# A change to a kernel

A Trainium2 kernel in Tile for eight cores. Each change is traced through the code before it is run; then its result is given, and at the end why.

## The inputs

From the reference program:

~~~python
kernel_name = 'mk_adj_resnorm_d2_adj_r2_6adcec'
_drawn_inputs = setup_float32
def setup_float32(seed: int=0):
    np.random.seed(seed)
    _w = jnp.asarray
    def _rec_inputs():
        import jax
        import jax.numpy as jnp
        _gk = jax.random.key(0)
        x = -0.0002928 + 1 * jax.random.normal(jax.random.fold_in(_gk, 1), (8192, 128), jnp.float32)
        _a = jax.random.bernoulli(jax.random.fold_in(_gk, 2), 0.000488281, (8192, 8192))
        _a = jnp.logical_or(_a, jnp.eye(8192, dtype=bool))
        _af = _a.astype(jnp.float32)
        _af = _af * jax.random.uniform(jax.random.fold_in(_gk, 3), (8192, 8192), jnp.float32, 0.05, 6.10351e-05)
        adj = _af
        return (x, adj)
    x, adj = _rec_inputs()
    def _L0_gnn_setup():
        import jax, jax.numpy as jnp
        import numpy as np
        N_NODES = 8192
        D_FEAT = 128
        key = jax.random.key(0)
        k1, k2, k3, k4 = jax.random.split(key, 4)
        X = jax.random.normal(k1, (N_NODES, D_FEAT), dtype=jnp.float32)
        A_hat = jax.random.uniform(k2, (N_NODES, N_NODES), dtype=jnp.float32) / N_NODES
        w = jax.random.uniform(k3, (N_NODES,), dtype=jnp.float32)
        W_agg = jax.random.normal(k4, (D_FEAT, D_FEAT), dtype=jnp.float32) / np.sqrt(D_FEAT)
        return {'X': X, 'A_hat': A_hat, 'w': w, 'W_agg': W_agg}
    _L0_gnn_all = _L0_gnn_setup()
    _L0_gnn_in = {k: v for k, v in _L0_gnn_all.items() if k in ('w', 'W_agg')}
    del _L0_gnn_all
    def _L1_gnn_setup():
        import jax, jax.numpy as jnp
        import numpy as np
        N = 8192
        F_IN = 128
        F_OUT = 128
        EPS = 0.0001
        key = jax.random.key(0)
        k1, k2, k3 = jax.random.split(key, 3)
        features = jax.random.normal(k1, (N, F_IN), dtype=jnp.float32)
        adj = jax.random.uniform(k2, (N, N), dtype=jnp.float32)
        limit = float(np.sqrt(6.0 / (F_IN + F_OUT)))
        weight = jax.random.uniform(k3, (F_IN, F_OUT), dtype=jnp.float32, minval=-limit, maxval=limit)
        return {'features': features, 'adj': adj, 'weight': weight}
    _L1_gnn_all = _L1_gnn_setup()
    _L1_gnn_in = {k: v for k, v in _L1_gnn_all.items() if k in ('weight',)}
    del _L1_gnn_all
    return {'x': x, 'adj': adj, 'L0_gnn_w': _L0_gnn_in['w'], 'L0_gnn_W_agg': _L0_gnn_in['W_agg'], 'L1_gnn_weight': _L1_gnn_in['weight']}
def setup_float32(seed=0):
    import zlib
    import numpy as np
    out = dict(_drawn_inputs(seed))
    spreads = {}
    factors = {}
    for name, (base, spread) in spreads.items():
        noise = np.random.default_rng([zlib.crc32(name.encode()), seed]).standard_normal(out[name].shape)
        drawn = base * np.exp(spread * noise) if base else spread * noise
        out[name] = jnp.asarray(drawn.astype(out[name].dtype))
    for name, factor in factors.items():
        out[name] = (out[name] * factor).astype(out[name].dtype)
    return out
def setup_inputs():
    return {k: jnp.asarray(v).astype(jnp.bfloat16) for k, v in setup_float32(0).items()}
~~~

## The kernel

This version passes the check below.

~~~python
from contextlib import ExitStack
import concourse.bass as bass
from concourse import mybir
from concourse.libnrt import PhysicalAddress, get_dma_mask_from_physical, logical_to_physical_core_id
F32 = mybir.dt.float32
BF16 = mybir.dt.bfloat16
ACTF = mybir.ActivationFunctionType
ALU = mybir.AluOpType
ENG = mybir.EngineType
NB = 4
NK = 8
NR = 8
P = 128
NSTAGE = 7
SPLIT = 48
XG = ((0, 2), (2, 5), (5, 8))
NG = len(XG)
NF = 2
ARRIVED = 3 * 16 + 4 * 8
def input_shard_spec():
    return {
        "adj": (("core_a", "core_b", "hbm"), None),
        "x": (("core_a", "core_b", "hbm"), None),
        "L0_gnn_w": (("core_a", "core_b", "hbm"),),
    }
class Plan:
    def __init__(self, ahead):
        self.tasks = {}
        self.ahead = ahead
    def add(self, name, eng, dur, deps=(), prio=0, lat=0.0, emit=None):
        self.tasks[name] = dict(eng=eng, dur=dur, deps=list(deps), prio=prio, lat=lat, emit=emit, n=len(self.tasks))
    def order(self):
        done, start, free = {}, {}, {}
        left = dict(self.tasks)
        while left:
            best = {}
            for name, t in left.items():
                if any(d not in done for d in t["deps"]):
                    continue
                ready = max([done[d] for d in t["deps"]], default=0.0)
                if t["eng"] == "dma" and t["prio"] and next(n for n in left if left[n]["eng"] == "dma" and left[n]["prio"]) != name:
                    continue
                best.setdefault(t["eng"], []).append((ready, name))
            pick = None
            for eng, c in best.items():
                f = free.get(eng, 0.0)
                s = max(f, min(r for r, _ in c))
                seen = s
                if eng in self.ahead:
                    urgent = [(left[n]["prio"], max(f, r)) for r, n in c if left[n]["prio"] <= 0 and r <= s + self.ahead[eng]]
                    if urgent:
                        seen = s = min(urgent)[1]
                    else:
                        seen = s + self.ahead[eng]
                name = min((n for r, n in c if r <= s), key=lambda n: (left[n]["prio"], left[n]["n"]))
                if pick is None or (seen, left[name]["n"]) < pick[:2]:
                    pick = (seen, left[name]["n"], name, s)
            name, s = pick[2:]
            t = left.pop(name)
            start[name] = s
            free[t["eng"]] = s + t["dur"]
            done[name] = s + t["dur"] + t["lat"]
        return sorted(start, key=lambda n: (start[n], self.tasks[n]["n"])), start
def kernel(tc, ins, outs):
    nc = tc.nc
    x, adj, wv, W0, W1 = (ins[k] for k in ("x", "adj", "L0_gnn_w", "L0_gnn_W_agg", "L1_gnn_weight"))
    out = outs[0]
    x_k = x[:, :].rearrange("(p e) d -> p (e d)", p=P, e=NK)
    w_k = wv[:].rearrange("(p e) -> p e", p=P, e=NK)
    a_k = adj[:, :].rearrange("(qq ii e) (r q c) -> e qq q ii r c", qq=4, ii=32, e=NK, r=NR, q=4, c=256)
    o_k = out[:, :].rearrange("(r p e) d -> p r e d", r=NR, p=P, e=NK)
    with ExitStack() as es:
        const = es.enter_context(tc.tile_pool(name="const", bufs=1))
        stage = es.enter_context(tc.tile_pool(name="stage", bufs=NSTAGE))
        work = es.enter_context(tc.tile_pool(name="work", bufs=2))
        ps0 = es.enter_context(tc.tile_pool(name="ps0", bufs=2, space=bass.MemoryType.PSUM))
        ps1 = es.enter_context(tc.tile_pool(name="ps1", bufs=1, space=bass.MemoryType.PSUM))
        psw = es.enter_context(tc.tile_pool(name="psw", bufs=2, space=bass.MemoryType.PSUM))
        Xs = const.tile([P, NR, NK, P], BF16, name="Xs")
        Xf = Xs[:].rearrange("p r e d -> p (r e d)")
        X1 = const.tile([P, NK, NR, P], BF16, name="X1")
        At = [const.tile([P, 32, 2, 4, 32], F32, name=f"At{b}") for b in range(NB)]
        w0 = const.tile([P, P], BF16, name="w0")
        w1 = const.tile([P, P], BF16, name="w1")
        w1l = const.tile([P, P], BF16, name="w1l")
        w1e = const.tile([P, P + 1], BF16, name="w1e")
        xo = const.tile([P, NK, P], BF16, name="xo")
        wl = const.tile([P, NK], BF16, name="wl")
        sg = const.tile([P, NK], F32, name="sg")
        sc = const.tile([P, NK], F32, name="sc")
        sel = const.tile([P, 1], F32, name="sel")
        eps = const.tile([P, 1], F32, name="eps")
        dmy = const.tile([P, 1], F32, name="dmy")
        wrm = const.tile([P, 4 * P], BF16, name="wrm")
        x1o = const.tile([P, NK, P], BF16, name="x1o")
        snd = [const.tile([P, P], BF16, name=f"snd{k}") for k in range(NK)]
        ones = const.tile([P, P], F32, name="ones")
        part = const.tile([P, 2, 4], F32, name="part")
        rows = const.tile([P, 4, 32], F32, name="rows")
        diag = const.tile([P, 32], F32, name="diag")
        inv = const.tile([P, P], F32, name="inv")
        xe = const.tile([P, P], F32, name="xe")
        hc = const.tile([P, P], BF16, name="hc")
        osd = [const.tile([P, 2, P], BF16, name=f"osd{b}") for b in range(NB)]
        yp = [const.tile([P, P], BF16, name=f"yp{n}") for n in range(2)]
        acc1 = [ps1.tile([P, 2, P], F32, name=f"acc1_{k}") for k in range(NB)]
        nc.vector.memset(eps[:], 1e-5)
        nc.vector.memset(wrm[:], 0.0)
        nc.gpsimd.memset(ones[:], 1.0)
        for y in yp:
            nc.gpsimd.memset(y[:], 1.0)
        for k in range(NK):
            nc.gpsimd.memset(snd[k][:, P - 1:P], 1.0)
        nc.gpsimd.iota(sel[:], pattern=[[0, 1]], base=-(P - 1), channel_multiplier=1, allow_small_or_imprecise_dtypes=True)
        cc = es.enter_context(tc.collective(
            replica_groups=[list(range(8))], shared_outs=[X1[:], Xs[:]], sems=2 * NK + 1 + NG))
        es.enter_context(tc.manual_schedule(engines={ENG.PE, ENG.DVE, ENG.Activation, ENG.Pool}))
        def consts():
            nc.scalar.activation(sg[:], wl[:], ACTF.Sigmoid)
            nc.scalar.activation(dmy[:], eps[:], ACTF.Abs_reciprocal_sqrt)
            nc.vector.tensor_scalar(sc[:], sg[:], -1.0, 2.0, op0=ALU.mult, op1=ALU.add)
        def late_consts():
            nc.gpsimd.dma_start(out=w1[:], in_=W1[:, :])
            nc.gpsimd.dma_start(out=w1l[:], in_=W1[P - 1:P, :].broadcast_to([P, P]))
            nc.gpsimd.tensor_sub(w1e[:, :P], w1[:], w1l[:])
            nc.gpsimd.tensor_scalar(w1e[:, P:], sel[:], 0.0, None, op0=ALU.is_equal)
            nc.gpsimd.iota(rows[:], pattern=[[-32, 4], [-1, 32]], base=0, channel_multiplier=1, allow_small_or_imprecise_dtypes=True)
            nc.gpsimd.tensor_scalar(rows[:], rows[:], 0.0, None, op0=ALU.is_equal)
            nc.gpsimd.tensor_add(rows[:, :2], rows[:, :2], rows[:, 2:])
            nc.gpsimd.tensor_add(diag[:], rows[:, 0], rows[:, 1])
        def moving(b):
            return At[b][:].rearrange("p t c a i -> p t (c a i)").bitcast(BF16).rearrange("p t (i two) -> p t i two", two=2)
        T = {}
        def everywhere(sends):
            for arm in tc.SwitchCoreId([ENG.Pool]):
                me = arm.logical % NR
                for slot, src, sem in sends:
                    sides = {}
                    for r in range(NR):
                        phys = logical_to_physical_core_id(arm.logical - me + r, arm.node_id_4)
                        pa = PhysicalAddress.from_phys(phys, node_id=arm.node_id_4)
                        mask = get_dma_mask_from_physical(arm.pa.phys, phys)
                        sides.setdefault(mask, []).append(bass.Dst(slot(me)) if r == me else bass.Dst(
                            slot(me), rid=pa.rid, pnc=pa.pnc, write_sem=sem.sem))
                    for mask in sorted(sides):
                        cc.remote_dma_fused([bass.RemoteDMATransfer(
                            srcs=[bass.Src(src)], dsts=sides[mask], dma_engine_mask=mask)])
        def gather_x():
            xf = xo[:].rearrange("p e d -> p (e d)")
            nc.sync.dma_start(out=xf, in_=x_k)
            everywhere([(lambda me, e0=e0, e1=e1: Xf[:, (me * NK + e0) * P:(me * NK + e1) * P],
                         xf[:, e0 * P:e1 * P], cc.sems[2 * NK + 1 + g]) for g, (e0, e1) in enumerate(XG)])
            for g, (e0, e1) in enumerate(XG):
                cc.wait_inc(cc.sems[2 * NK + 1 + g], ARRIVED, acquire=[Xs[:, :, e0:e1]])
            nc.gpsimd.dma_start(out=wl[:], in_=w_k)
            nc.gpsimd.dma_start(out=w0[:], in_=W0[:, :])
        def load_a(k, qq):
            st = T["st", k, qq] = stage.tile([P, NR, 256], BF16, name="st")
            for q in range(4):
                nc.sync.dma_start(out=st[32 * q:32 * q + 32], in_=a_k[k, qq, q])
        def transpose(k, qq, h):
            nc.vector.transpose(
                At[k // 2][:, 16 * h:16 * h + 16, k % 2, qq].rearrange("p (r b) i -> p r b i", b=NB),
                T["st", k, qq][:, 4 * h:4 * h + 4].rearrange("p r c -> p (r c)").bitcast(F32).rearrange(
                    "p (r jj b) -> p r b jj", r=4, b=NB))
        def l0(k, h, steps):
            if ("acc", k) not in T:
                T["acc", k] = ps0.tile([P, 8, 64], F32, name="acc0")
            acc = T["acc", k]
            Ab = moving(k // 2)
            c0 = (k % 2) * P + 64 * h
            for r, e in steps:
                nc.tensor.matmul(acc[:, h], Xs[:, r, e], Ab[:, r * 4 + e // 2, c0:c0 + 64, e % 2],
                                 start=(r == 0 and e == 0 and h == 0),
                                 stop=(r == NR - 1 and e == NK - 1), skip_group_check=True)
        def copy0(k):
            y = T["y", k] = work.tile([P, P], BF16, name="y0")
            nc.scalar.copy(y[:], T["acc", k][:, 0:2].rearrange("p h i -> p (h i)"))
        def mmz0(k):
            z = T["z", k] = psw.tile([P, 4 * P], F32, name="z")
            nc.tensor.matmul(z[:, :P], T["y", k][:], w0[:], start=True, stop=True)
        def relu0(k):
            t = T["t", k] = work.tile([P, P], F32, name="t0")
            nc.scalar.activation(t[:], T["z", k][:, :P], ACTF.Relu, scale=sg[:, k:k + 1])
        def stats(h, key, p0=0, p1=P):
            tag = str(key[0])
            st = work.tile([P, 6], F32, name=f"bs{tag}")
            mv = work.tile([P, 2], F32, name=f"mv{tag}")
            nc.vector.bn_stats(st[p0:p1], h[p0:p1])
            nc.vector.bn_aggr(mv[p0:p1], st[p0:p1])
            T[key] = [h, mv]
        def root(key, p0=0, p1=P):
            rs = work.tile([P, 1], F32, name=f"rs{key[0]}")
            nc.scalar.activation(rs[p0:p1], T[key][1][p0:p1, 1:2], ACTF.Abs_reciprocal_sqrt, bias=eps[p0:p1])
            T[key].append(rs)
        def normal(eng, dst, w, key, p0=0, p1=P):
            h, mv, rs = T[key]
            eng.tensor_scalar(dst, h[p0:p1, :w], mv[p0:p1, 0:1], rs[p0:p1], op0=ALU.subtract, op1=ALU.mult)
        def ln0(k):
            h_ = work.tile([P, P], F32, name="h0")
            nc.vector.scalar_tensor_tensor(h_[:], xo[:, k], sc[:, k:k + 1], T["t", k][:], op0=ALU.mult, op1=ALU.add)
            stats(h_, (0, k))
        def exch(k):
            h_, mv, rs = T[0, k]
            if k < NF:
                everywhere([(lambda me: X1[:, k, me], snd[k][:], cc.sems[k])])
                inc = ARRIVED
            else:
                inc = cc.remote_dma_broadcast_einops(X1[:, k], snd[k][:], remote_sem=cc.sems[k], repeat="R p d -> S p R d")
            nc.gpsimd.tensor_scalar(x1o[:, k], h_[:], mv[:, 0:1], rs[:], op0=ALU.subtract, op1=ALU.mult)
            if k == NK - 1:
                nc.gpsimd.tensor_scalar(xe[:], x1o[:, k], 1e-4, None, op0=ALU.add)
            cc.wait_inc(cc.sems[k], inc, acquire=[X1[:, k]])
        A = lambda n, h: (n, acc1[n][:, h])
        pieces = [(i, 0, P, A(i % 4, i // 4)) for i in range(NK - 1)]
        pieces += [(NK - 1, SPLIT, P, A(3, 1)), (NK - 1, 0, SPLIT, A(1, 0))]
        NI = len(pieces)
        started = set()
        def columns(n):
            _, p0, p1, _ = pieces[n]
            return [(a, a + 64) for a in (0, 64)] if p1 - p0 == P else [(p0, p1)]
        def l1(k, n, a, z):
            i, p0, p1, (bank, acc) = pieces[n]
            Ab = moving(i // 2)
            c0 = (i % 2) * P
            bank = (bank, n == NI - 1)
            for r in range(NR):
                nc.tensor.matmul(acc[:, a:z], X1[:, k, r], Ab[:, r * 4 + k // 2, c0 + a:c0 + z, k % 2],
                                 start=bank not in started, stop=k == NK - 1 and r == NR - 1, skip_group_check=True)
                started.add(bank)
        def rowsum(qq, h):
            st = T["st", NK - 1, qq][:, 4 * h:4 * h + 4]
            nc.scalar.activation(st, st, ACTF.Copy, accum_out=part[:, h, qq:qq + 1])
        def spread():
            nc.gpsimd.tensor_add(part[:, 0], part[:, 0], part[:, 1])
            nc.gpsimd.tensor_tensor(rows[:], diag[:].unsqueeze(1).to_broadcast([P, 4, 32]),
                                    part[:, 0].unsqueeze(2).to_broadcast([P, 4, 32]), op=ALU.mult)
        def total():
            T["sum"] = ps0.tile([P, 8, 64], F32, name="acc0")
            nc.tensor.matmul(T["sum"][:, 0:2].rearrange("p h i -> p (h i)"), ones[:],
                             rows[:].rearrange("p q i -> p (q i)"), start=True, stop=True)
        def invert():
            nc.vector.reciprocal(inv[:], T["sum"][:, 0:2].rearrange("p h i -> p (h i)"))
        def scale1(n):
            _, p0, p1, (_, acc) = pieces[n]
            y = T["y1", n] = yp[n - NI]
            nc.vector.tensor_tensor(y[:, p0:p1], acc[:, p0:p1], inv[:, p0:p1], op=ALU.mult)
        def last1(n):
            p1 = pieces[n][2]
            h_ = work.tile([P, P], F32, name="h1")
            nc.vector.scalar_tensor_tensor(h_[:p1], T["z1", n][:p1, :P], 0.0, xe[:p1], op0=ALU.max, op1=ALU.add)
            stats(h_, (1, n), 0, p1)
        def centre(n):
            p1 = pieces[n][2]
            h, mv = T[1, n][:2]
            nc.vector.tensor_scalar(hc[:p1], h[:p1], mv[:p1, 0:1], None, op0=ALU.subtract)
        def finish(n, dst):
            p1 = pieces[n][2]
            nc.vector.tensor_scalar(dst, hc[:p1], T[1, n][2][:p1], None, op0=ALU.mult)
        def copy1(n):
            _, p0, p1, (_, acc) = pieces[n]
            y = T["y1", n] = work.tile([P, P], BF16, name="y1")
            nc.scalar.copy(y[:, p0:p1], acc[:, p0:p1])
        def mmz1(n):
            z = T["z1", n] = psw.tile([P, 4 * P], F32, name="z")
            nc.tensor.matmul(z[:, :P + 1], T["y1", n][:], w1e[:], start=True, stop=True)
        def recip1(n):
            p0, p1 = 0, pieces[n][2]
            rr = T["rr", n] = work.tile([P, 1], F32, name="rr")
            nc.vector.reciprocal(rr[p0:p1], T["z1", n][p0:p1, P:P + 1])
        def relu1(n):
            p0, p1 = 0, pieces[n][2]
            t = T["t1", n] = work.tile([P, P], F32, name="t1")
            z, rr = T["z1", n], T["rr", n]
            nc.scalar.activation(t[p0:p1], z[p0:p1, :P], ACTF.Relu, scale=rr[p0:p1])
        def ln1(n):
            i, p0, p1 = pieces[n][0], 0, pieces[n][2]
            h_ = work.tile([P, P], F32, name="h1")
            nc.vector.scalar_tensor_tensor(h_[p0:p1], T["t1", n][p0:p1], 1e-4, x1o[p0:p1, i], op0=ALU.add, op1=ALU.add)
            stats(h_, (1, n), p0, p1)
        def store(n):
            i, p0, p1, _ = pieces[n]
            b, c = i // 2, i % 2
            if b < NB - 1:
                if c == 0:
                    return
                Ost = Xf[:, 2048 * b:2048 * b + 2048].rearrange("p (r c d) -> p r c d", r=NR, c=2)
                inc = cc.remote_dma_broadcast_einops(Ost, osd[b][:], remote_sem=cc.sems[NK + n], repeat="R p c d -> S p R c d")
                cc.wait_inc(cc.sems[NK + n], inc, acquire=[Ost])
                nc.sync.dma_start(out=o_k[:, :, 2 * b:2 * b + 2].rearrange("p r e d -> p r (e d)"),
                                  in_=Ost.rearrange("p r c d -> p r (c d)"))
                return
            Ost = Xf[:, 2048 * b:2048 * b + 2048].rearrange("p (r c d) -> p r c d", r=NR, c=2)
            mine = Ost[p0:p1, :, c]
            inc = cc.remote_dma_broadcast_einops(mine, osd[b][p0:p1, c], remote_sem=cc.sems[NK + n], repeat="R p d -> S p R d")
            cc.wait_inc(cc.sems[NK + n], inc, acquire=[mine])
            if c == 1:
                for a, z in ((p0, p0 + 32), (p0 + 32, p1)):
                    nc.sync.dma_start(out=o_k[a:z, :, 2 * b:2 * b + 2].rearrange("p r e d -> p r (e d)"),
                                      in_=Ost[a:z].rearrange("p r c d -> p r (c d)"))
        def warm(n):
            for _ in range(n):
                nc.tensor.matmul(acc1[3][:].rearrange("p a i -> p (a i)"), wrm[:, :P], wrm[:, :2 * P], start=True, stop=True)
        gather_x()
        warm(52)
        pl = Plan({"dve": 0.45, "pe": 0.05, "act": 1.0})
        halves = [(k, qq) for k in range(NK) for qq in range(4)]
        loads = [("A", n) for n in range(32)]
        small = {}
        pl.add("start", "dma", 1.15 + 0.76)
        for g, (e0, e1) in enumerate(XG):
            pl.add(("X", g), "p2p", (4.5 if g == 0 else 0.0) + 1.2 * (e1 - e0))
        pl.add("own", "own", 3.5)
        for g in range(NG):
            pl.add(("S", g), "dma", 0.2 * (XG[g][1] - XG[g][0]), ["own"])
        for ld in loads:
            deps = [("T", ld[1] - NSTAGE, 1)] if ld[0] == "A" and ld[1] >= NSTAGE else []
            for q in range(3):
                pl.add(ld + (q,), "dma", 0.397 + small.get(ld, 0), deps, prio=1)
            emit = lambda kq=halves[ld[1]]: load_a(*kq)
            pl.add(ld, "dma", 0.397 + small.get(ld, 0), deps, prio=1, lat=1.0)
            pl.add(("I",) + ld, "sp", 0.1, deps, emit=emit)
        pl.add("C", "dve", 0.1, [("X", NG - 1)], emit=consts)
        pl.add("W", "pool", 2.0, [("x", 3)], emit=late_consts)
        for n, (k, qq) in enumerate(halves):
            for h in range(2):
                pl.add(("T", n, h), "dve", 0.61, [("A", n)], prio=1, lat=0.12, emit=lambda k=k, qq=qq, h=h: transpose(k, qq, h))
        for k in range(NK):
            for h in range(2):
                td = [("T", 4 * k + 2 * h + a, c) for c in range(2) for a in range(2)]
                if k < 2:
                    for g, (e0, e1) in enumerate(XG):
                        steps = [(r, e) for r in range(NR) for e in range(e0, e1)]
                        pl.add(("M", k, h, g), "pe", 0.265 * (e1 - e0), td + [("X", g)], prio=1,
                               emit=lambda k=k, h=h, steps=steps: l0(k, h, steps))
                else:
                    for c in range(2):
                        steps = [(r, e) for r in range(4 * c, 4 * c + 4) for e in range(NK)]
                        pl.add(("M", k, h, c), "pe", 1.06, td[:2 * c + 2], prio=1,
                               emit=lambda k=k, h=h, steps=steps: l0(k, h, steps))
            md = [m for m in pl.tasks if m[0] == "M" and m[1] == k]
            pl.add(("c0", k), "act", 0.36, md, lat=0.18, emit=lambda k=k: copy0(k))
            pl.add(("z0", k), "pe", 0.07, [("c0", k)], lat=0.2, emit=lambda k=k: mmz0(k))
            pl.add(("r0", k), "act", 0.25, [("z0", k), "C"], lat=0.2, emit=lambda k=k: relu0(k))
            pl.add(("n0", k), "dve", 0.8, [("r0", k)], lat=0.2, prio=1, emit=lambda k=k: ln0(k))
            pl.add(("q0", k), "act", 0.19, [("n0", k)], lat=0.14, emit=lambda k=k: root((0, k)))
            pl.add(("e0", k), "dve", 0.26, [("q0", k)], lat=0.0, prio=0 if k < NF else 1, emit=lambda k=k: normal(nc.vector, snd[k][:, :P - 1], P - 1, (0, k)))
            pl.add(("x", k), "pool", 0.1, [("e0", k)], lat=1.4, emit=lambda k=k: exch(k))
            pl.add(("d", k), "dma", 0.23 if k < NF else 0.73, [("x", k)], lat=2.2 if k < NF else 0.55, prio=0)
            for n, (i, p0, p1, _) in enumerate(pieces):
                for a, z in columns(n):
                    pl.add(("L", k, n, a), "pe", max(0.204, 0.00414 * (z - a)), [("d", k)] + [("T", 4 * i + c, 1) for c in range(a // 32, (z + 31) // 32)],
                           prio=2 + n + k / 100, emit=lambda k=k, n=n, a=a, z=z: l1(k, n, a, z))
        for qq in range(4):
            for h in range(2):
                pl.add(("R", qq, h), "act", 1.45, [("T", 4 * NK - 4 + qq, h)], lat=0.1, prio=2, emit=lambda qq=qq, h=h: rowsum(qq, h))
        pl.add("rows", "pool", 0.7, [("R", qq, h) for qq in range(4) for h in range(2)], lat=0.1, emit=spread)
        pl.add("sum", "pe", 0.3, ["rows", ("c0", NK - 2)], lat=0.2, emit=total)
        pl.add("inv", "dve", 0.9, ["sum"], lat=0.1, emit=invert)
        for n, (i, p0, p1, _) in enumerate(pieces):
            cols, p0 = columns(n), 0
            dst = osd[i // 2][:p1, i % 2]
            zd = [("c1", n)] + ([("b1" if n < NI else "n1", n - 2)] if n >= 2 else [])
            ld = [("L", k, n, a) for k in range(NK) for a, _ in cols]
            if n < NI - 2:
                pl.add(("c1", n), "act", 0.36, ld, lat=0.18, emit=lambda n=n: copy1(n))
                pl.add(("z1", n), "pe", 0.07, zd, lat=0.1, emit=lambda n=n: mmz1(n))
                pl.add(("a1", n), "dve", 0.1, [("z1", n), "W"], lat=0.1, emit=lambda n=n: recip1(n))
                pl.add(("b1", n), "act", 0.25, [("a1", n)], lat=0.2, emit=lambda n=n: relu1(n))
                pl.add(("n1", n), "dve", 0.75, [("b1", n)], lat=0.2, emit=lambda n=n: ln1(n))
                pl.add(("q1", n), "act", 0.19, [("n1", n)], lat=0.14, emit=lambda n=n, p0=p0, p1=p1: root((1, n), p0, p1))
                pl.add(("e1", n), "dve", 0.26, [("q1", n)],
                       emit=lambda n=n, p0=p0, p1=p1, dst=dst: normal(nc.vector, dst, P, (1, n), p0, p1))
            else:
                pl.add(("c1", n), "dve", 0.2, ld + ["inv"], lat=0.18, emit=lambda n=n: scale1(n))
                pl.add(("z1", n), "pe", 0.07, zd, lat=0.2, emit=lambda n=n: mmz1(n))
                pl.add(("n1", n), "dve", 0.75, [("z1", n)], lat=0.12, emit=lambda n=n: last1(n))
                pl.add(("q1", n), "act", 0.19, [("n1", n)], lat=0.14, emit=lambda n=n, p0=p0, p1=p1: root((1, n), p0, p1))
                if n == NI - 1:
                    pl.add(("h1", n), "dve", 0.26, [("n1", n)], emit=lambda n=n: centre(n))
                    pl.add(("e1", n), "dve", 0.16, [("q1", n), ("h1", n)], emit=lambda n=n, dst=dst: finish(n, dst))
                else:
                    pl.add(("e1", n), "dve", 0.26, [("q1", n)],
                           emit=lambda n=n, p0=p0, p1=p1, dst=dst: normal(nc.vector, dst, P, (1, n), p0, p1))
            pl.add(("s", n), "pool", 0.1, [("e1", n)], lat=2.0, emit=lambda n=n: store(n))
        for t in ("c1", "z1", "n1", "q1", "h1", "e1"):
            pl.tasks[t, NI - 1]["prio"] = -1
        seq, start = pl.order()
        pe_free = None
        for name in seq:
            t = pl.tasks[name]
            if t["eng"] == "pe":
                if pe_free is not None and start[name] - pe_free > 1.0:
                    warm(int((start[name] - pe_free - 0.3) / 0.131))
                pe_free = start[name] + t["dur"]
            if pl.tasks[name]["emit"]:
                pl.tasks[name]["emit"]()
~~~

## The check

Each version is built for the chip and then run in the instruction-level simulator with its race detector on. The run must end, and the outputs must be finite and agree with the reference within bounds. A version can fail by a data race, a semaphore race, a deadlock, NaN or inf, wrong values, a read of memory that it has not written, or a refusal by the build. The simulator fills memory that was never written with NaN and refuses most reads of bytes that still belong to an earlier tile. Tile gives a tile its slot at its first write; tiles of one tag take their slots in the order in which the code first writes them, while other ready work may be reordered; a deadlock over slots is found when the kernel is built.

## Change 1, to the kernel above

~~~diff
--- before.py
+++ after.py
@@ -353,7 +353,7 @@
                            prio=2 + n + k / 100, emit=lambda k=k, n=n, a=a, z=z: l1(k, n, a, z))
         for qq in range(4):
             for h in range(2):
-                pl.add(("R", qq, h), "act", 1.45, [("T", 4 * NK - 4 + qq, h)], lat=0.1, prio=2, emit=lambda qq=qq, h=h: rowsum(qq, h))
+                pl.add(("R", qq, h), "act", 1.05, [("T", 4 * NK - 4 + qq, h)], lat=0.1, prio=2, emit=lambda qq=qq, h=h: rowsum(qq, h))
         pl.add("rows", "pool", 0.7, [("R", qq, h) for qq in range(4) for h in range(2)], lat=0.1, emit=spread)
         pl.add("sum", "pe", 0.3, ["rows", ("c0", NK - 2)], lat=0.2, emit=total)
         pl.add("inv", "dve", 0.9, ["sum"], lat=0.1, emit=invert)
@@ -363,12 +363,12 @@
             zd = [("c1", n)] + ([("b1" if n < NI else "n1", n - 2)] if n >= 2 else [])
             ld = [("L", k, n, a) for k in range(NK) for a, _ in cols]
             if n < NI - 2:
-                pl.add(("c1", n), "act", 0.36, ld, lat=0.18, emit=lambda n=n: copy1(n))
+                pl.add(("c1", n), "act", 0.36, ld, lat=0.18, prio=1, emit=lambda n=n: copy1(n))
                 pl.add(("z1", n), "pe", 0.07, zd, lat=0.1, emit=lambda n=n: mmz1(n))
                 pl.add(("a1", n), "dve", 0.1, [("z1", n), "W"], lat=0.1, emit=lambda n=n: recip1(n))
-                pl.add(("b1", n), "act", 0.25, [("a1", n)], lat=0.2, emit=lambda n=n: relu1(n))
+                pl.add(("b1", n), "act", 0.25, [("a1", n)], lat=0.2, prio=1, emit=lambda n=n: relu1(n))
                 pl.add(("n1", n), "dve", 0.75, [("b1", n)], lat=0.2, emit=lambda n=n: ln1(n))
-                pl.add(("q1", n), "act", 0.19, [("n1", n)], lat=0.14, emit=lambda n=n, p0=p0, p1=p1: root((1, n), p0, p1))
+                pl.add(("q1", n), "act", 0.19, [("n1", n)], lat=0.14, prio=1, emit=lambda n=n, p0=p0, p1=p1: root((1, n), p0, p1))
                 pl.add(("e1", n), "dve", 0.26, [("q1", n)],
                        emit=lambda n=n, p0=p0, p1=p1, dst=dst: normal(nc.vector, dst, P, (1, n), p0, p1))
             else:
~~~

### Trace

1. The diff by hunk. Hunk 1: the planner duration of each `("R", qq, h)` goes from 1.45 to 1.05. It is a model number; `rowsum` and its buffers (`st`, `part`) are untouched. Hunk 2: `("c1", n)`, `("b1", n)` and `("q1", n)` for n = 0..6 go from priority 0 to 1. These emit `copy1`, `relu1` and `root`, which use work tags `y1`, `t1`, `rs1`. No operand, shape, semaphore or bank of these tasks changes; emission order can.

2. What does priority 1 mean to `order()`? On act, a task with `prio <= 0` is urgent, and act idles up to 1.0 for it. The three kinds lose that, so an R (prio 2) may now start when none of them is ready at `s`. Among ready tasks they still beat R, and ties go to the lower creation number. Every dependency is still honoured, so the question is hazards that no dependency lists: slots with two buffers.

3. Can layer 1 mix with layer 0? `("c1", 0)` needs `("L", 7, 0, a)`, which needs `("d", 7)`, hence `x`, `e0`, `q0`, `n0`, `r0`, `z0` of k = 7. All seven other chains feed the same list. Tag `z` passes cleanly from `mmz0` to `mmz1`; the three tasks cannot displace layer 0.

4. Tag `h1`: `ln1(n)` needs the slot that `normal` of n-2 frees, both on DVE. If `n1(n)` were emitted before `e1(n-2)`, DVE would wait on itself. Nothing lists that edge. Could an R delay `q1(n-2)` enough? `z1(n)` needs `b1(n-2)`, so `a1(n)` is ready only after `n1(n-2)` is, and the latter has the lower number. DVE therefore runs `n1(n-2)` first, ending at E. `a1(n)` ends no earlier than E+0.1, making `b1(n)` ready at E+0.2 or later; `q1(n-2)` is ready at E+0.2.

5. At equal priority `q1(n-2)` is created first and wins the tie, leaving only a rounding tie uncovered. With `q1(n-2)` starting at q, `e1(n-2)` is ready at q+0.33 and `n1(n)` not before q+0.19+0.45. So `e1(n-2)` goes first even with an R of 1.05 ahead. Lowering all three kinds together preserves this. The same order covers `mv1` and `rs1`; `t1` is covered since `a1(n)` follows `n1(n-2)`.

6. Tag `y1`: `copy1(n)` needs `mmz1(n-2)` finished, and that needs `b1(n-4)` on act. Would `c1(4)` be emitted before `b1(0)`? With d7 at 0 and earlier L work done, `c1(0)` starts at 0.53, `z1(0)` at 1.07, `a1(0)` at 1.24, `b1(0)` at 1.44; `c1(4)` is ready only near 2.87. If an R holds act from 0.53 to 1.58, the copies run at 1.58, 1.94, 2.30, 2.66, and `b1(0)` is ready at about 2.5 to 2.8, before a fifth copy at 3.02. An R taken after `c1(0)` (0.89 to 1.94) leaves `b1(0)` ready at its end, ahead by number.

7. A correction to step 6's spacing: PE is not idle before d7. L for k below 7 on seven pieces is about 49 × 0.53 = 26, against roughly 2 free per load group. So later pieces still owe several k at d7, and `c1(4)` to `c1(6)` come later still, which widens the margin. A middle copy, `c1(5)`, needs `z1(3)` and thus `b1(1)`, near 2.05 in that run.

8. Does the same backlog keep piece 8 off bank 1? `A(1, 0)` is reused with a fresh `start`, and per the Trainium skill's PSUM page that clears the bits of the whole bank, including piece 5's half. Its L tasks have priority 10 and up, against 3.xx and 7.xx for pieces 1 and 5, so they go last while backlog exists. Shorter Rs shift d7 only slightly; the backlog absorbs that.

9. End of the run: `inv` needs all eight Rs, so `c1(7)` and `c1(8)` follow them and no R can delay their chains. `z1(8)` needs `b1(6)`, `z1(7)` needs `b1(5)`. If 8 overtakes 7, `z1(7)` needs `b1(6)`, already emitted. `total()` takes an `acc0` slot after `("c0", 6)`, and M(7) was first written long before. `store(1)` reads both halves of `osd[0]`; `e1(0)` precedes `e1(1)`.

10. Weighing: no data operation changed, and slot orders hold by number ties rather than by urgency. The riskiest place is `h1` reuse, closed by `("z1", n)` depending on `("b1", n - 2)`. What remains is an unsimulated order whose slots deadlock. The forecast is a pass.

Verdict before the run: it passes the check (chance of passing: 88 in 100).

### Result

The version deadlocked.

~~~text
concourse.bass_interp.DeadlockException: Deadlock detected!
Tile h1_7561 (needed by I-7562, InstTensorScalarPtr from kernel.py::279) is waiting for a slot of tag 'h1' (without tag= or offset=, a tile's tag is its name) of pool 'work' (bufs=2); all of that tag's slots are held by h1_7495, h1_7525.
If the tiles on a line above must be live at the same time, raise bufs= for their tag or give some of them another tag.
Core 0, ins I-7565, InstBNStats from kernel.py::189 deadlocked waiting for instruction I-7562, InstTensorScalarPtr from kernel.py::279 to complete in instruction I-7565
Core 0, ins I-7566, InstBNStatsAggregate from kernel.py::190 deadlocked waiting for instruction I-7565, InstBNStats from kernel.py::189 to complete in instruction I-7566
Core 0, ins I-7597, InstTensorScalarPtr from kernel.py::198 deadlocked waiting for instruction I-7566, InstBNStatsAggregate from kernel.py::190 to start in instruction I-7597
Core 0, ins I-7607, InstActivation from kernel.py::194 deadlocked waiting for instruction I-7566, InstBNStatsAggregate from kernel.py::190 to complete in instruction I-7607
Core 0, ins I-7609, InstReciprocal from kernel.py::270 deadlocked waiting for instruction I-7597, InstTensorScalarPtr from kernel.py::198 to start in instruction I-7609
Core 0, ins I-7611, InstTensorScalarPtr from kernel.py::279 deadlocked waiting for instruction I-7609, InstReciprocal from kernel.py::270 to start in instruction I-7611
Core 0, ins I-7611, InstTensorScalarPtr from kernel.py::279 deadlocked waiting for instruction I-7562, InstTensorScalarPtr from kernel.py::279 to start in instruction I-7611
Core 0, ins I-7614, InstBNStats from kernel.py::189 deadlocked waiting for instruction I-7611, InstTensorScalarPtr from kernel.py::279 to complete in instruction I-7614
Core 0, ins I-7614, InstBNStats from kernel.py::189 deadlocked waiting for instruction I-7565, InstBNStats from kernel.py::189 to start in instruction I-7614
[cut]
~~~

## Trying a fix

The printed excerpt is cut. Line 279 is `ln1`: I-7562 needs a third `h1`, while a `normal` at line 198, I-7597, stands behind it on DVE. Likely it frees h1_7495. Step 5 left a rounding tie. Let E be the end of `n1(n-2)`, with `a1(n)` following at once. `q1(n-2)` is ready at E+0.2 and `b1(n)` at (E+0.1)+0.1; in doubles between 64 and 128 the latter rounds one unit lower, so `b1(n)` goes first. `prio=1` on `b1` and `q1` then sets it off: act's `seen` lags by 1.0, so DVE takes `n1(n)` before `q1(n-2)` is placed and `e1(n-2)` is known. A repair can list the slot edge, which holds whatever the rounding. `last1` shares `h1`, and `copy1` has a like unlisted edge on `y1`.

~~~diff
--- before.py
+++ after.py
@@ -363,10 +363,12 @@
             zd = [("c1", n)] + ([("b1" if n < NI else "n1", n - 2)] if n >= 2 else [])
             ld = [("L", k, n, a) for k in range(NK) for a, _ in cols]
+            hd = [("e1", n - 2)] if n >= 2 else []
+            yd = [("z1", n - 2)] if n >= 2 else []
             if n < NI - 2:
-                pl.add(("c1", n), "act", 0.36, ld, lat=0.18, prio=1, emit=lambda n=n: copy1(n))
+                pl.add(("c1", n), "act", 0.36, ld + yd, lat=0.18, prio=1, emit=lambda n=n: copy1(n))
                 pl.add(("z1", n), "pe", 0.07, zd, lat=0.1, emit=lambda n=n: mmz1(n))
                 pl.add(("a1", n), "dve", 0.1, [("z1", n), "W"], lat=0.1, emit=lambda n=n: recip1(n))
                 pl.add(("b1", n), "act", 0.25, [("a1", n)], lat=0.2, prio=1, emit=lambda n=n: relu1(n))
-                pl.add(("n1", n), "dve", 0.75, [("b1", n)], lat=0.2, emit=lambda n=n: ln1(n))
+                pl.add(("n1", n), "dve", 0.75, [("b1", n)] + hd, lat=0.2, emit=lambda n=n: ln1(n))
                 pl.add(("q1", n), "act", 0.19, [("n1", n)], lat=0.14, prio=1, emit=lambda n=n, p0=p0, p1=p1: root((1, n), p0, p1))
                 pl.add(("e1", n), "dve", 0.26, [("q1", n)],
@@ -375,5 +377,5 @@
                 pl.add(("c1", n), "dve", 0.2, ld + ["inv"], lat=0.18, emit=lambda n=n: scale1(n))
                 pl.add(("z1", n), "pe", 0.07, zd, lat=0.2, emit=lambda n=n: mmz1(n))
-                pl.add(("n1", n), "dve", 0.75, [("z1", n)], lat=0.12, emit=lambda n=n: last1(n))
+                pl.add(("n1", n), "dve", 0.75, [("z1", n)] + hd, lat=0.12, emit=lambda n=n: last1(n))
                 pl.add(("q1", n), "act", 0.19, [("n1", n)], lat=0.14, emit=lambda n=n, p0=p0, p1=p1: root((1, n), p0, p1))
                 if n == NI - 1:
~~~

Every `n1(n)` now follows `e1(n-2)`, so at most two `h1` and two `mv1` tiles live at once, also where piece 8 overtakes piece 7. `copy1(n)` follows `mmz1(n-2)`, which closes `y1`. The added edges all point to lower pieces, so no cycle arises. What remains is a shifted plan: a PE gap above 1.0 would make `warm` overwrite `acc1[3]` before piece 7 is read. No L task gained a dependency, so that weighs little. Chance of passing: 85 in 100.

The patched version passed the check.

The run confirms that the edges remove the deadlock; the patched version was not run on a chip. It cures the fault and keeps all of the change. It gives up only freedom to emit `n1` and `c1` early. The `yd` edge was not tested alone; nor were the rounding and the lag of 1.0. Without that lag `n1(n)`, ready at E+0.65, could also beat `e1(n-2)` at E+0.78. So the statement that `prio=1` sets it off is not shown: the new priorities or the shorter R duration may have moved the plan into this order, and no plan is printed. `t1` could get a `b1`-after-`n1` edge.

## Why change 1 failed

Rule: with `bufs=2` and a fixed order on each engine, unless the slot of piece n-1 can come free first, neither the last reader of the tile of piece n-2 nor anything that it waits for may stand behind the first write of piece n on that write's engine. For `h1` both run on VectorE, so `normal` of piece n-2 must be emitted first. Message and code together give it: a release queued on VectorE behind the write that waits for it never comes. The passing kernel had no such edge for `h1`. What protected it was, likely, only that its modelled times avoided the inversion; the plan is not printed.

On a chip. The build stops while the instructions are being ordered, so no program exists and nothing reaches a chip.

The trace in hindsight. Step 5 went wrong: "leaving only a rounding tie uncovered". It named a gap and then left it. Its conclusions "So `e1(n-2)` goes first even with an R of 1.05 ahead" and "Lowering all three kinds together preserves this" are what the message refutes; that rounding is what broke the order is likely, not shown. `done[name] = s + t["dur"] + t["lat"]` adds 0.75 then 0.2 on one side, and 0.1 twice after E on the other. Times above 64 were plausible: 32 loads of 4 × 0.397 already take about 51, before layer 1 starts to finish. Its gap of q+0.33 against q+0.64 holds only once `q1(n-2)` is first. "The same order covers `mv1` and `rs1`" rests on that order and falls with it.

Step 10 is false as well where it calls `h1` reuse closed and says that slot orders hold by number ties: `("b1", n - 2)` orders nothing against `e1(n-2)`. Step 2 was incomplete: without urgent tasks `seen = s + self.ahead[eng]`, so the moment at which ScalarE commits also moves by 1.0, and the trace never replayed that. Step 6's sample timings for `y1` prove no order either; the patched version adds an edge there, and no run shows whether `y1` would have failed.

To carry over. When a change touches durations or priorities in a planner that fixes engine order, require a path of listed dependencies from each slot's last reader to its next writer wherever the engine orders could otherwise close a cycle. An order that rests on equal modelled times must be checked in floating point, not treated as a tie.
